# A change to a kernel

A Trainium2 kernel in raw Bass. Each change is traced through the code before it is run; then its result is given, and at the end why.

## The inputs

From the reference program:

~~~python
kernel_name = 'mk_seq_postln_d1_jaxref_r8_44db34'
~~~

The reference program's inputs, by name, type and shape:

~~~text
L0_attn_hidden_states: float32 [2, 1024, 512]
L0_attn_up_w: float32 [128, 512]
L0_attn_gate_w: float32 [128, 512]
L0_attn_local_point: float32 [128]
L0_attn_local_approx_output: float32 [512, 128]
L0_attn_fuse_weight: float32 [512, 128, 6]
L0_attn_discount_factor: float32 [6]
L0_attn_ffn_gate_w: float32 [1248, 512]
L0_attn_ffn_up_w: float32 [1248, 512]
L0_attn_ffn_down_w: float32 [512, 1248]
L0_ffn_c1_w: float32 [16, 512]
L0_ffn_c2_w: float32 [1792, 16]
L0_ffn_w1: float32 [1792, 512]
L0_ffn_w2t: float32 [1792, 512]
~~~

## The kernel

This version passes the check below. Parts that the changes do not touch are left out, as marked.

~~~python
from contextlib import ExitStack, contextmanager
import concourse.bass as bass
from concourse import mybir
F32 = mybir.dt.float32
F16 = mybir.dt.float16
BF16 = mybir.dt.bfloat16
I32 = mybir.dt.int32
U8 = mybir.dt.uint8
ALU = mybir.AluOpType
ACT = mybir.ActivationFunctionType
AX = mybir.AxisListType
P = 128
TOKENS, H, S, G = 2048, 512, 128, 6
F1, F2, RANK, SPARSITY = 1248, 1792, 16, 32
THD, EPS = 2.5, 1e-5
KC = H // P
GT = 512
GROUPS = TOKENS // GT
TPG = GT // P
# ... lines 20 to 35 left out
TERMS = G + 1
RING = 3
XT_AT = W2_AT
FUSE_AT = XT_AT + 2 * KC * GT
UG_AT = FUSE_AT + (TERMS + 1) * H
TERM_AT = UG_AT + KC * 2 * S
UNUSED_AT = TERM_AT + TERMS * GT
assert UNUSED_AT + TPG * H <= W1_AT - W1_SLOT
TOP = 13
# ... lines 45 to 52 stand in the diff
        self.engine, self.sem, self.base, self.n = engine, sem, 0, 0
    def did(self, instruction):
        instruction.then_inc(self.sem, 1)
        self.n += 1
    def settle(self):
        self.engine.wait_ge(self.sem, self.base + self.n)
# ... lines 59 to 66 left out
def program(nc, x, x_t, ug_t, point, discount, fuse_t, w1_all, c1_rep, c2_rep, w2_all, consts, out):
    ctx = ExitStack()
    with ctx:
        def sb(name, shape, dt):
            return ctx.enter_context(nc.sbuf_tensor(name, shape, dt))
        def sem(name):
            return ctx.enter_context(nc.semaphore(name))
# ... lines 74 to 76 left out
        xs = sb("xs", [P, GROUPS * 2 * KC * GT], F16)
        work = sb("work", [P, 2 * 3072], F16)
        work32 = work[:, :].bitcast(F32)
        c2_stack = sb("c2_stack", [P, F2], BF16)
        c1_parts = sb("c1_parts", [P, 2 * KC * P], F16)
# ... lines 82 to 85 left out
        point_sb = sb("point_sb", [P, 1], F32)
        disc_sb = sb("disc_sb", [P, G], F32)
# ... lines 88 to 91 left out
        ident32 = const_sb[:, 4 + SPARSITY:4 + SPARSITY + P]
        x_part, peak = sc[:, 0:4], sc[:, 5:8]
        w2_part_max = sc[:, 0:5]
        w_part = sc[:, 8:12]
        x_exp, x_scale, x_inv = sc[:, 16:20], sc[:, 20:24], sc[:, 24:28]
# ... lines 97 to 100 left out
        factor = sc[:, 53:53 + G]
        c1_part, c1_spare, c1_exp, c1_scale, c1_inv = [sc[:, i:i + 1] for i in range(59, 64)]
# ... lines 103 to 105 left out
        t_part = small[:, 0:4]
        t_exp, t_scale, t_inv, t_in = small[:, 8:12], small[:, 12:16], small[:, 16:20], small[:, 20:24]
        f_part, f_max, f_exp, f_scale, f_inv = small[:, 24:27], small[:, 27:28], small[:, 28:29], small[:, 29:30], small[:, 30:31]
        fuse_scale = small[:, 31:31 + TERMS]
        u_max, d_max, d_two, k_two, factor_max, silu_first = [small[:, i:i + 1] for i in range(38, 44)]
        def words(at, n):
            return big32[:, at:at + n]
        xt = [words(XT_AT + i * KC * GT, KC * GT) for i in range(2)]
        fuse_raw = [words(FUSE_AT + (m + 1) * H, H) for m in range(TERMS)]
        ug = words(UG_AT, KC * 2 * S)
        def fuse_part(m, part):
            at = 2 * (FUSE_AT + m * H) + part * H
            return big16[:, at:at + H]
        def term_part(m, part, a=0, n=GT):
            at = 2 * (TERM_AT + m * GT) + part * GT + a
# ... lines 121 to 127 stand in the diff
            at = 2 * W1_AT + k * 2 * H + part * H
            return lambda a, n: big16[:, bass.ds(s * (2 * W1_SLOT) + (at + a), n)]
        def w2_part(c, k, part):
            at = 2 * W2_AT + k * 2 * H + part * H
            return lambda a, n: big16[:, bass.ds(c * (2 * W2_SLOT) + (at + a), n)]
        def x_part16(g, part, kc, a=0, n=GT):
            return xs[:, bass.ds(g * (2 * KC * GT) + ((part * KC + kc) * GT + a), n)]
        act32 = [work32[:, j * GT:(j + 1) * GT] for j in range(2)]
        def act_part(pair, j, part, a=0, n=GT):
            return work[:, bass.ds((pair % 2) * (4 * GT) + (4 * GT + (2 * j + part) * GT + a), n)]
        def spare_x(g, a, n):
            return xs[:, g * 2 * KC * GT + a:g * 2 * KC * GT + a + n]
        c2_raw = spare_x(GROUPS - 2, 0, 2 * F2).bitcast(F32)
        c1_raw = spare_x(GROUPS - 1, 0, 2 * KC * P).bitcast(F32)
        c2_round = spare_x(GROUPS - 1, 2 * KC * P, F2).bitcast(BF16)
# ... lines 143 to 155 left out
        mask = big16[:, mask_at:mask_at + TPG * 2 * P].bitcast(BF16)
        def bank(name):
            return ctx.enter_context(nc.psum_tensor(name, [P, 512], F32))
        pa, pb, pick_a, pick_b = bank("pa"), bank("pb"), bank("pick_a"), bank("pick_b")
        acc = [bank(f"acc{t}") for t in range(TPG)]
# ... lines 161 to 175 stand in the diff
        factor_ready, fuse_hi, u_copied, xhi_ready = sem("factor_ready"), sem("fuse_hi"), sem("u_copied"), sem("xhi_ready")
        term_hi, c2_cast = sem("term_hi"), sem("c2_cast")
        point_negated = sem("point_negated")
        sum_copied, rows_started = sem("sum_copied"), sem("rows_started")
        silu_ready, act_hi = sem("silu_ready"), sem("act_hi")
        w1_hi, w2_hi = sem("w1_hi"), sem("w2_hi")
        x1_hi, x1t_copied, c1_hi = sem("x1_hi"), sem("x1t_copied"), sem("c1_hi")
        act_lo, peak_ready, term_lo = sem("act_lo"), sem("peak_ready"), sem("term_lo")
        fuse_lo = sem("fuse_lo")
        vstep = sem("vstep")
        delta_ready, terms_ready, banks_added = sem("delta_ready"), sem("terms_ready"), sem("banks_added")
        term_scaled, fuse_scaled, c2_rest = sem("term_scaled"), sem("fuse_scaled"), sem("c2_rest")
        max_part, x_scaled, w_scaled, xlo_ready = sem("max_part"), sem("x_scaled"), sem("w_scaled"), sem("xlo_ready")
        w1_lo, w2_lo, swiglu_ready = sem("w1_lo"), sem("w2_lo"), sem("swiglu_ready")
        x1_ready, x1_lo, z_stacked, score_used = sem("x1_ready"), sem("x1_lo"), sem("z_stacked"), sem("score_used")
        c1_scaled, c1_lo = sem("c1_scaled"), sem("c1_lo")
        f_scaled, t_scaled = sem("f_scaled"), sem("t_scaled")
        c2_stacked, mask_ready, rows_out = sem("c2_stacked"), sem("mask_ready"), sem("rows_out")
# ... lines 194 to 201 left out
        act_passed, vector_passed, tensor_passed = sem("act_passed"), sem("vector_passed"), sem("tensor_passed")
        FUSE_LOADS = ((0, 3), (3, 6), (6, TERMS))
        def u_bank(g):
            return (pa, pick_a)[g % 2]
        def delta_bank(g):
            return (pb, pick_b)[g % 2]
        def apart(engine, passed):
            engine.sem_inc(passed, 1)
        block = ctx.enter_context(nc.Block())
# ... lines 211 to 221 stand in the diff
            for dst, src in ((point_sb[:, :], point), (disc_sb[:, :], discount)):
                sp.dma_start(dst, src).then_inc(vectors_in, 16)
# ... lines 224 to 231 stand in the diff
            half = C1 // 2 * W1_SLOT
            def load_w1(i):
                sp.dma_start(w1_raw[:, i * half:(i + 1) * half], w1_all[:, i * half:(i + 1) * half]).then_inc(w1_in[i], 16)
            load_w1(0)
            for g in (2, 3):
                sp.wait_ge(delta_pre_ready, g - 1)
                sp.wait_ge(xlo_ready, g - 1)
                load_xt(g)
# ... lines 240 to 242 left out
            sp.wait_ge(rows_started, GROUPS * TPG)
            for i, (c0, c1) in enumerate(W2_PIECES):
                if c0 == 0:
                    sp.wait_ge(xlo_ready, GROUPS)
                if c1 == C2:
                    sp.wait_ge(w1_lo, 3 * C1)
                sp.dma_start(w2_raw[:, c0 * W2_SLOT:c1 * W2_SLOT], w2_all[:, c0 * W2_SLOT:c1 * W2_SLOT]).then_inc(w2_in[i], 16)
            for g in range(GROUPS - 1):
                sp.wait_ge(rows_out, TPG * (g + 1))
                sp.dma_start(out[g * GT:(g + 1) * GT, :].rearrange("(t p) m -> p t m", p=P),
                             rows[:, g * TPG:(g + 1) * TPG, :]).then_inc(out_done, 16)
            for t in range(TPG):
                tile = (GROUPS - 1) * TPG + t
                sp.wait_ge(rows_out, tile + 1)
                sp.dma_start(out[tile * P:(tile + 1) * P, :], rows[:, tile, :]).then_inc(out_done, 16)
            sp.wait_ge(out_done, 16 * (GROUPS - 1 + TPG))
        @block.tensor
        def _(pe):
            def split_product(dst, weights, g, stop=True):
                apart(pe, tensor_passed)
                for kc in range(KC):
                    for wp, xp in ((0, 0), (0, 1), (1, 0)):
                        mm = nc.tensor.matmul(dst[:, :], weights(wp)(kc * P, P), x_part16(g, xp, kc),
                                              start=(kc == 0 and wp == xp), stop=(stop and kc == KC - 1 and wp == 1))
                return mm
            def second_product(pair, j, weights, first, last, done=None, free=None):
                for t in range(TPG):
                    if free is not None:
                        pe.wait_ge(banks_added, free(t))
                    if t == 0 or free is not None:
                        apart(pe, tensor_passed)
                    for ap, wp in ((0, 0), (0, 1), (1, 0)):
                        mm = nc.tensor.matmul(acc[t][:, :], act_part(pair, j, ap, t * P, P), weights(wp)(0, H),
                                              start=(first and ap == wp), stop=(last and ap == 1))
# ... lines 277 to 311 stand in the diff
                    if g == 0:
                        pe.wait_ge(fuse_lo, m + 1)
                    for t in range(TPG):
                        if m == 0 and g:
                            pe.wait_ge(sum_copied, (g - 1) * TPG + t + 1)
                        for tp, fp in ((0, 0), (0, 1), (1, 0)):
                            mm = nc.tensor.matmul(acc[t][:, :], term_part(m, tp, t * P, P), fuse_part(m, fp),
                                                  start=(m == 0 and tp == fp), stop=(m == G and tp == 1))
                        if m == G:
# ... lines 321 to 330 stand in the diff
                    up_and_delta(g + 1)
                taylor(g)
            def transposes(tile, dst, free):
                pe.wait_ge(x1_lo, tile + 1)
                pe.wait_ge(score_used, free)
                for part in range(2):
                    for kc in range(KC):
                        mm = nc.tensor.transpose(dst[:, :].bitcast(F16)[:, part * H + kc * P:part * H + (kc + 1) * P],
                                                 x1_part[part][:, kc * P:(kc + 1) * P], ident16[:, :])
                mm.then_inc(x1t_ready, 1)
            def z_product(tile, g, t, dst, free):
                pe.wait_ge(score_used, free)
                pe.wait_ge(x1t_copied, tile + 1)
                for kc in range(KC):
                    for wp, xp in ((0, 0), (0, 1), (1, 0)):
                        mm = nc.tensor.matmul(dst[:, 0:P], c1_parts[:, (wp * KC + kc) * P:(wp * KC + kc + 1) * P],
                                              x_part16(g, xp, kc, t * P, P),
                                              start=(kc == 0 and wp == xp), stop=(kc == KC - 1 and wp == 1))
                mm.then_inc(z_ready, 1)
            def scores(tile, k, dst):
                pe.wait_ge(z_stacked, tile + 1)
                nc.tensor.matmul(dst[:, 0:PICK_COLS], z_stack, c2_stack[:, k * PICK_COLS:(k + 1) * PICK_COLS],
                                 start=True, stop=True).then_inc(score_ready, 1)
            def unit1(g, u, tile=None, start=False, converted=False, after_gate=None):
                for j in range(2):
# ... lines 356 to 361 left out
                    split_product(pa, lambda part: w1_part(s, 0, part), g).then_inc(gate_ready, 1)
# ... lines 363 to 372 left out
                    split_product(pb, lambda part: w1_part(s, 1, part), g).then_inc(up_ready, 1)
                    if tile is not None:
                        if j == 1:
                            pe.wait_ge(score_used, tile * PICKS + (PICKS + 2))
                        scores(tile, 2 * j + 1, pick_b)
            def down(g, u, kind, tile=None):
                before = g * U1 + u - 1
                for j in range(2):
# ... lines 381 to 384 left out
                    second_product(before, j, lambda part: w1_part(slot, 2, part), first, last,
                                   done=down_ready if last else None,
                                   free=(lambda t: added(1, g - 1, t)) if first else None)
                    if tile is not None:
                        if j == 0:
                            transposes(tile, pick_a, tile * PICKS + 3)
                        else:
                            z_product(tile, g - 1, u - 1, pick_b, tile * PICKS + 4)
# ... lines 393 to 401 left out
            pe.wait_ge(u_copied, GROUPS)
            pe.wait_ge(delta_ready, GROUPS)
            for u in range(U1):
                unit1(0, u, start=(u == 0), converted=True,
                      after_gate=(lambda: peaks(PEAK_W2, [w_part[:, 2:3]], pick_b)) if u == U1 - 1 else None)
# ... lines 407 to 421 left out
            def second2(g, u, kind, after_first):
                before = g * U2 + u - 1
                for j in range(2):
# ... lines 425 to 427 left out
                    second_product(before + GROUPS * U1, j, lambda part: w2_part(c, 1, part), first, last,
# ... lines 429 to 432 left out
            def hidden(dst, c, g, unit, j):
                apart(pe, tensor_passed)
                split_product(dst, lambda part: w2_part(c, 0, part), g, stop=False)
                if j == 0:
                    pe.wait_ge(mask_ready, unit + 1)
                for t in range(TPG):
                    mm = nc.tensor.matmul(dst[:, t * P:(t + 1) * P], mask[:, (t * 2 + j) * P:(t * 2 + j + 1) * P],
                                          lower16, start=False, stop=(t == TPG - 1))
                mm.then_inc(hid_ready, 1)
            def unit2(g, u, after_first, after_hidden, after_third, kind, start=False, by_tile=False):
                for j, dst in enumerate((pa, pb)):
# ... lines 444 to 446 left out
                    hidden(dst, u * 2 + j, g, g * U2 + u, j)
                    (after_first, after_hidden)[j]()
                if kind == "phase 1":
                    before = GROUPS * U1 - 1
                    for j in range(2):
                        pe.wait_ge(act_lo, before * 2 + j + 1)
                        second_product(before, j, lambda part: w1_part(1 - j, 2, part), False, j == 1,
# ... lines 454 to 474 left out
            def z2(tile):
                return lambda: z_product(tile, GROUPS - 1, tile - (GROUPS - 1) * TPG, pick_b, tile * PICKS + 4)
# ... lines 477 to 498 left out
            for t in range(TPG):
                for j in range(2):
                    for ap, wp in ((0, 0), (0, 1), (1, 0)):
                        mm = nc.tensor.matmul(acc[t][:, :], act_part(before + GROUPS * U1, j, ap, t * P, P),
                                              w2_part(C2 - 2 + j, 1, wp)(0, H), start=False, stop=(j == 1 and ap == 1))
                mm.then_inc(sparse_ready, 1)
        @block.scalar
        def _(act):
            act.wait_ge(vectors_in, 16 * 2)
# ... lines 508 to 511 left out
                act.activation(fuse_part(m, 0), fuse_raw[m], ACT.Copy, scale=fuse_scale[:, m:m + 1]).then_inc(fuse_hi, 1)
            def x_hi(g, i):
                act.wait_ge(x_scaled, g + 1)
                act.activation(xs[:, bass.ds(g * (2 * KC * GT), KC * GT)], xt[i], ACT.Copy,
                               scale=x_scale[:, bass.ds(g, 1)]).then_inc(xhi_ready, 1)
            def make_delta(g):
# ... lines 518 to 526 stand in the diff
                    if g:
                        act.wait_ge(rows_started, (g - 1) * TPG + t + 1)
                    act.activation(taylor_sum[t], acc[t][:, :], ACT.Copy, scale=t_inv[:, g:g + 1]).then_inc(sum_copied, 1)
            def terms_high(g):
                act.wait_ge(u_ready, g + 1)
                act.wait_ge(term_scaled, g + 1)
                if g:
                    act.wait_ge(term_lo, g * TERMS + 1 - RING)
                act.activation(term[g * TERMS % RING], u_bank(g)[:, :], ACT.Copy, scale=t_in[:, g:g + 1]).then_inc(u_copied, 1)
                for m in range(TERMS):
                    n = g * TERMS + m
                    if m:
                        act.wait_ge(terms_ready, g * G + m)
                    else:
                        act.wait_ge(u_copied, g + 1)
                    if g and m < G:
                        act.wait_ge(term_used, (g - 1) * G + m + 1)
                    elif g:
                        act.wait_ge(taylor_ready, g * TPG)
# ... lines 546 to 551 stand in the diff
                        act.wait_ge(c2_rest, 1)
                        act.activation(c2_round, c2_raw, ACT.Copy).then_inc(c2_cast, 1)
                    if g == 3 and m == 2:
                        copy_sums(2)
                    if g == 3 and m == 4:
                        act.wait_ge(c2_stacked, 1)
                        x_hi(2, 0)
                    if g == 3 and m == 5:
                        x_hi(3, 1)
# ... lines 561 to 565 left out
                            act.wait_ge(w1_lo, 3 * (d - 1) + k + 1)
                        act.activation(w1_part(s, k, 0)(0, H), w1_raw[:, s * W1_SLOT + k * H:s * W1_SLOT + (k + 1) * H],
                                       ACT.Copy, scale=w_scale[:, 0:1]).then_inc(w1_hi, 1)
            make_delta(0)
            act.wait_ge(fuse_scaled, 1)
# ... lines 571 to 577 stand in the diff
            act.wait_ge(c1_scaled, 1)
            act.activation(c1_parts[:, 0:KC * P], c1_raw, ACT.Copy, scale=c1_scale).then_inc(c1_hi, 1)
            act.wait_ge(c2_in, 16)
            act.activation(c2_round, c2_raw, ACT.Copy).then_inc(c2_cast, 1)
            copy_sums(1)
# ... lines 583 to 614 left out
            def x1t_copy(g, t, src):
                act.wait_ge(x1t_ready, g * TPG + (t + 1))
                apart(act, act_passed)
                dst = xs[:, bass.ds(g * (2 * KC * GT), 2 * KC * GT)].rearrange("p (k t) -> p k t", k=2 * KC)
                act.activation(dst[:, :, bass.ds(t * P, P)], src[:, :].bitcast(F16).rearrange("p (k t) -> p k t", k=2 * KC),
# ... lines 620 to 628 left out
            def prepare(u):
                def go(at, j):
                    if at == 0:
                        if (u, j) in W1_BEFORE_UP:
                            w1_high(*W1_BEFORE_UP[u, j])
                    elif (u, j) in W1_AFTER_UP:
                        w1_high(*W1_AFTER_UP[u, j])
                    elif (u, j) == (0, 1):
                        copy_sums(3)
                    if u == U1 - 1:
                        prepare_w2(2 * j + at)
# ... lines 640 to 644 left out
            swiglu(1, 0, slots=lambda at, j: prepare_w2(4 + 2 * j + at))
# ... lines 646 to 652 left out
            def hidden(g, u, high=None, copy=None):
                for j in range(2):
# ... lines 655 to 658 left out
                    act.activation(act32[j], (pa, pb)[j][:, :], ACT.Relu, scale=HID_SCALE)
                    act.activation(act_part(GROUPS * U1 + g * U2 + u, j, 0), (pa, pb)[j][:, :], ACT.Relu,
# ... lines 661 to 678 left out
        def _(pool):
# ... lines 680 to 682 left out
            def terms_low(g):
                for m in range(TERMS):
                    n = g * TERMS + m
                    pool.wait_ge(term_hi, n + 1)
                    nc.gpsimd.tensor_tensor(term_part(m, 1), term[n % RING], term_part(m, 0), ALU.subtract).then_inc(term_lo, 1)
# ... lines 688 to 704 left out
        def _(dve):
            v = nc.vector
            steps = Steps(dve, vstep)
            step, settle = steps.did, steps.settle
# ... lines 709 to 711 left out
            def power_scales(m, e, s, inv, signal):
                m, e, s, inv = (a.bitcast(I32) for a in (m, e, s, inv))
                step(v.tensor_scalar(e, m, 0x7F800000, None, ALU.bitwise_and))
                settle()
                step(v.tensor_scalar(e, e, float((127 - 40) << 23), float((127 + 40) << 23), ALU.max, ALU.min))
                settle()
                step(v.tensor_scalar(inv, e, float(-(TOP << 23)), None, ALU.add))
                v.tensor_scalar(s, e, -1.0, float((254 + TOP) << 23), ALU.mult, ALU.add).then_inc(signal, 1)
            def take_tile(tile, t, scalar):
# ... lines 721 to 729 stand in the diff
                step(v.tensor_copy(ident16[:, :], ident32))
                step(v.tensor_copy(rev16[:, :], rev32))
            def rest_c2():
                dve.wait_ge(c2_cast, 1)
                v.scalar_tensor_tensor(out=c2_raw, in0=c2_round, scalar=c2_later, in1=c2_raw,
                                       op0=ALU.mult, op1=ALU.add).then_inc(c2_rest, 1)
            def stack_c2():
                dve.wait_ge(c2_cast, 2)
                v.scalar_tensor_tensor(out=c2_stack[:, :], in0=c2_round, scalar=c2_last, in1=c2_raw,
                                       op0=ALU.mult, op1=ALU.add).then_inc(c2_stacked, 1)
            def w1_max(i):
                dve.wait_ge(w1_in[i // 3], 16)
                at = (i // 3 * 5 + i % 3 * 2) * W1_SLOT
                n = (1 if i % 3 == 2 else 2) * W1_SLOT
                step(v.tensor_reduce(w1_part_max[:, i:i + 1], w1_raw[:, at:at + n], axis=AX.X, op=ALU.max,
                                     apply_absolute_value=True))
            def w1_low(d0, d1):
                for d in range(d0, d1):
                    s = C1 - 1 - d
                    for k in range(3):
                        dve.wait_ge(w1_hi, 3 * d + k + 1)
                        v.scalar_tensor_tensor(out=w1_part(s, k, 1)(0, H), in0=w1_raw[:, s * W1_SLOT + k * H:s * W1_SLOT + (k + 1) * H],
# ... lines 752 to 758 stand in the diff
                dve.wait_ge(x_scaled, GROUPS)
                settle()
                step(v.tensor_scalar(gate_out, x_inv, w_inv[:, 0:1], None, ALU.mult))
                step(v.tensor_scalar(up_out, x_scale, w_scale[:, 0:1], 2.0 ** -59, ALU.mult, ALU.mult))
                settle()
                step(v.scalar_tensor_tensor(out=spare, in0=gate_out, scalar=2.0 ** 59, in1=gate_out, op0=ALU.mult, op1=ALU.mult))
                settle()
                step(v.tensor_scalar(down_out, spare, w_inv[:, 0:1], None, ALU.mult))
                settle()
            def fuse_max(i):
                m0, m1 = FUSE_LOADS[i]
                dve.wait_ge(fuse_in[i], 16)
                step(v.tensor_reduce(f_part[:, i:i + 1], words(FUSE_AT + (m0 + 1) * H, (m1 - m0) * H), axis=AX.X, op=ALU.max,
                                     apply_absolute_value=True))
            def scale_fuse():
                dve.wait_ge(factor_ready, 1)
                step(v.tensor_reduce(factor_max, factor, axis=AX.X, op=ALU.max))
                settle()
                step(v.tensor_reduce(f_max, f_part, axis=AX.X, op=ALU.max))
                settle()
                step(v.scalar_tensor_tensor(out=f_max, in0=factor_max, scalar=1.0, in1=f_max, op0=ALU.max, op1=ALU.mult))
                settle()
                power_scales(f_max, f_exp, f_scale, f_inv, f_scaled)
                dve.wait_ge(f_scaled, 1)
# ... lines 783 to 793 stand in the diff
                dve.wait_ge(u_ready, g + 1)
                step(v.tensor_reduce(u_max, u_bank(g)[:, :], axis=AX.X, op=ALU.max, apply_absolute_value=True))
# ... lines 796 to 802 stand in the diff
                step(v.tensor_tensor(d_two, d_max, d_max, ALU.mult))
                settle()
                step(v.tensor_tensor(k_two, k_two, k_two, ALU.mult))
                step(v.tensor_tensor(d_two, d_two, d_two, ALU.mult))
                settle()
                step(v.scalar_tensor_tensor(out=d_two, in0=d_two, scalar=1.0, in1=k_two, op0=ALU.max, op1=ALU.mult))
                settle()
# ... lines 810 to 821 stand in the diff
                for m in range(1, TERMS):
                    n = g * TERMS + m
                    if m == 1:
                        dve.wait_ge(u_copied, g + 1)
                    else:
                        dve.wait_ge(terms_ready, g * G + m - 1)
# ... lines 828 to 835 stand in the diff
                    else:
                        between_terms(g, m)
            def fuse_low(m):
                dve.wait_ge(fuse_hi, m + 1)
                v.scalar_tensor_tensor(out=fuse_part(m, 1), in0=fuse_raw[m], scalar=fuse_scale[:, m:m + 1], in1=fuse_part(m, 0),
                                       op0=ALU.mult, op1=ALU.subtract).then_inc(fuse_lo, 1)
            def between_terms(g, m):
# ... lines 843 to 850 stand in the diff
                    rest_c2()
                elif g == 2 and m == 4:
                    w1_max(2)
                elif g == 3 and m == 2:
                    stack_c2()
                elif g == 3 and m in (3, 4, 5):
                    w1_max(m)
            def x_low(g):
                dve.wait_ge(xhi_ready, g + 1)
                lo = xs[:, ((g * 2 + 1) * KC) * GT:((g * 2 + 2) * KC) * GT]
                hi = xs[:, (g * 2 * KC) * GT:((g * 2 + 1) * KC) * GT]
# ... lines 862 to 880 stand in the diff
                if g == 0:
# ... lines 882 to 899 stand in the diff
            scale_phase1_sums()
            w1_low(0, W1_BEFORE)
            def swiglu(g, u, j):
                n = g * C1 + u * 2 + j
                dve.wait_ge(up_ready, n + 1)
                dve.wait_ge(silu_ready, n + 1)
                v.scalar_tensor_tensor(out=act32[j], in0=pb[:, :], scalar=up_out[:, bass.ds(g, 1)], in1=act32[j],
                                       op0=ALU.mult, op1=ALU.mult).then_inc(swiglu_ready, 1)
# ... lines 908 to 913 left out
            def moments(g, phase, tiles=range(TPG)):
# ... lines 915 to 918 left out
                settle()
# ... lines 920 to 922 left out
            def normalise(g, signal, tiles=range(TPG)):
                at = slice(tiles[0], tiles[-1] + 1)
                ve_, y_, ya_ = ve[:, at], y[:, at], ya[:, at]
                settle()
                step(v.tensor_scalar(ve_, mv[:, at, 1], EPS, None, ALU.add))
                settle()
                step(v.tensor_scalar(ya_.bitcast(I32), ve_.bitcast(I32), 1, None, ALU.logical_shift_right))
                settle()
                step(v.tensor_scalar(y_.bitcast(I32), ya_.bitcast(I32), -1.0, float(0x5F3759DF), ALU.mult, ALU.add))
                settle()
                for _ in range(NEWTON):
                    step(v.scalar_tensor_tensor(out=ya_, in0=y_, scalar=-0.5, in1=y_, op0=ALU.mult, op1=ALU.mult))
                    settle()
                    step(v.tensor_tensor(ya_, ya_, ve_, ALU.mult))
                    settle()
                    step(v.scalar_tensor_tensor(out=y_, in0=ya_, scalar=1.5, in1=y_, op0=ALU.add, op1=ALU.mult))
                    settle()
                for t in tiles:
                    v.tensor_scalar(row(g, t), row(g, t), mv[:, t, 0:1], y[:, t:t + 1],
                                    ALU.subtract, ALU.mult).then_inc(signal, 1)
            NEWTON = 3
            NORM_STEPS = 2 * TPG + 3 + 3 * NEWTON
            def x1_low(tile):
                dve.wait_ge(x1_hi, tile + 1)
                v.scalar_tensor_tensor(out=x1_part[1], in0=rows[:, bass.ds(tile, 1), :].rearrange("p a m -> p (a m)"),
                                       scalar=X1_SCALE, in1=x1_part[0], op0=ALU.mult, op1=ALU.subtract).then_inc(x1_lo, 1)
            def stack_z(tile, src):
                dve.wait_ge(z_ready, tile + 1)
                z = src[:, 0:P]
                step(v.tensor_copy(z_hi, z))
                settle()
                step(v.scalar_tensor_tensor(out=z_rest, in0=z_hi, scalar=z_later, in1=z, op0=ALU.mult, op1=ALU.add))
                settle()
                step(v.tensor_copy(z_mid, z_rest))
                settle()
                v.scalar_tensor_tensor(out=z_stack, in0=z_mid, scalar=z_last, in1=z_rest,
                                       op0=ALU.mult, op1=ALU.add).then_inc(z_stacked, 1)
            Z_STEPS, PICK_STEPS = 3, 3
            def pick(tile, k, src):
                q = tile * PICKS + k
                b = k % 2
                s = src[:, 0:PICK_COLS].rearrange("p (b j) -> p b j", j=SPARSITY)
# ... lines 965 to 967 left out
                step(v.tensor_reduce(block_max[b], s, axis=AX.X, op=ALU.max))
                settle()
                v.tensor_tensor(h, s, block_max[b].unsqueeze(2).broadcast_to([P, PB, SPARSITY]), ALU.is_equal).then_inc(score_used, 1)
                dve.wait_ge(score_used, PICKS + q + 1)
                step(v.tensor_tensor(r, h, rev16[:, :].unsqueeze(1).broadcast_to([P, PB, SPARSITY]), ALU.mult))
                settle()
                step(v.tensor_reduce(winner[:, bass.ds(tile, 1), k * PB:(k + 1) * PB].rearrange("p a b -> p (a b)"), r,
                                     axis=AX.X, op=ALU.max))
            def w2_low(c0, c1):
                dve.wait_ge(w_scaled, 2)
                with dve.Fori(c0, c1) as c:
                    for k in range(2):
                        dve.wait_ge(w2_hi, c * 2 + (k + 1))
                        v.scalar_tensor_tensor(out=w2_part(c, k, 1)(0, H), in0=big32[:, bass.ds(c * W2_SLOT + (W2_AT + W2_SHIFT + k * H), H)],
                                               scalar=w_scale[:, 1:2], in1=w2_part(c, k, 0)(0, H),
                                               op0=ALU.mult, op1=ALU.subtract).then_inc(w2_lo, 1)
            def w2_max(i):
                dve.wait_ge(w2_in[i], 16)
                c0, c1 = W2_PIECES[i]
                step(v.tensor_reduce(w2_part_max[:, i:i + 1], w2_raw[:, c0 * W2_SLOT:c1 * W2_SLOT], axis=AX.X,
                                     op=ALU.max, apply_absolute_value=True))
            def w2_peak():
                settle()
                v.tensor_reduce(w_part[:, 2:3], w2_part_max, axis=AX.X, op=ALU.max).then_inc(max_part, 1)
# ... lines 992 to 1120 left out
        for at, cut in ((0, piece // 3), (2, piece % 3)):
# ... lines 1122 to 1126 left out
def kernel(L0_attn_hidden_states, L0_attn_up_w, L0_attn_gate_w, L0_attn_local_point, L0_attn_local_approx_output,
# ... lines 1128 to 1134 left out
    X = a(L0_attn_hidden_states).reshape(TOKENS, H)
# ... lines 1136 to 1146 left out
    ug = np.concatenate([a(L0_attn_up_w), a(L0_attn_gate_w)], axis=0)
# ... lines 1148 to 1162 left out
    args = [nc.dram_tensor(f"in_{k}", arrays[k].shape, F32, kind="ExternalInput").ap() for k in INPUTS]
    args.append(nc.dram_tensor("out_0", (TOKENS, H), F32, kind="ExternalOutput").ap())
# ... lines 1165 to 1167 left out
~~~

## The check

Each version is built for the chip and then run in the instruction-level simulator with its race detector on. The run must end, and the outputs must be finite and agree with the reference within bounds. A version can fail by a data race, a semaphore race, a deadlock, NaN or inf, wrong values, a read of memory that it has not written, or a refusal by the build. The simulator fills memory that was never written with NaN and refuses most reads of bytes that still belong to an earlier tile. The race detector takes semaphore waits and drains, with what follows from them, as order. Queue order serves between TensorE's matmuls and transposes, except in the row-tile case below; on another engine it does not order a compute instruction's write after an earlier compute instruction's read, whatever the distance. It also counts as data races, when nothing orders them, two engines on one PSUM bank and 32-partition quadrant, reads included; two matmuls from different row tiles of one tiling mode into one bank and quadrant; and two Pool instructions in which different Q7 cores both read or both write the same 16 partitions, the cores being counted from each operand's start partition. A wait on an engine's compute instruction covers its earlier compute instructions. Most reads of SBUF or PSUM bytes last written under another tensor's name are refused, padding included.

## Change 1, to the kernel above

~~~diff
--- before.py
+++ after.py
@@ -45,8 +45,8 @@
 X1_SCALE = 2.0 ** 9
 HID_SCALE = 2.0 ** -17
 CONST_COLS = 4 + SPARSITY + P
-PEAK_PARTS = (2, 5, 7, 9, 10, 11)
-PEAK_W1, PEAK_W2 = GROUPS, GROUPS + 1
+PEAK_PARTS = (2, 3, 5, 7, 9, 10, 11)
+PEAK_X1, PEAK_W1, PEAK_W2 = 2, GROUPS + 1, GROUPS + 2
 LOWER = 2.0 ** 34
 class Steps:
     def __init__(self, engine, sem):
@@ -121,7 +121,7 @@
             return big16[:, at:at + n]
         taylor_sum = [words(UNUSED_AT + t * H, H) for t in range(TPG)]
         term = [work32[:, i * GT:(i + 1) * GT] for i in range(RING)]
-        delta, keep, delta_keep = [work32[:, (RING + i) * GT:(RING + i + 1) * GT] for i in range(3)]
+        delta_size = work32[:, RING * GT:(RING + 1) * GT]
         w1_raw = words(W1_AT - W1_SLOT, C1 * W1_SLOT)
         w2_raw = words(W2_AT + W2_SHIFT, C2 * W2_SLOT)
         def w1_part(s, k, part):
@@ -161,15 +161,14 @@
         pick_bank = [pick_a, pick_b]
         fuse_in = [sem(f"fuse_in{i}") for i in range(3)]
         vectors_in, const_in, small_in, c2_in = [sem(n) for n in ("vectors_in", "const_in", "small_in", "c2_in")]
-        first_in = [sem(f"first_in{kc}") for kc in range(KC)]
-        second_in = [sem(f"second_in{kc}") for kc in range(KC)]
-        xt_in = [sem("xt_in0"), sem("xt_in1")]
+        ug_in = [sem(f"ug_in{kc}") for kc in range(KC)]
+        xt_in = [[sem(f"xt_in{g}_{kc}") for kc in range(KC)] for g in range(GROUPS)]
         rows_in = [sem(f"rows_in{g}") for g in range(GROUPS)]
         w1_in = [sem("w1_in0"), sem("w1_in1")]
         w2_in = [sem(f"w2_in{i}") for i in range(5)]
         out_done = sem("out_done")
         u_ready, delta_pre_ready, taylor_ready = sem("u_ready"), sem("delta_pre_ready"), sem("taylor_ready")
-        term_used = sem("term_used")
+        term_used, delta_sized = sem("term_used"), sem("delta_sized")
         gate_ready, up_ready, down_ready = sem("gate_ready"), sem("up_ready"), sem("down_ready")
         x1t_ready, z_ready, score_ready = sem("x1t_ready"), sem("z_ready"), sem("score_ready")
         hid_ready, sparse_ready = sem("hid_ready"), sem("sparse_ready")
@@ -211,11 +210,11 @@
         @block.sync
         def _(sp):
             for kc in range(KC):
-                sp.dma_start(ug[:, kc * 2 * S:(kc + 1) * 2 * S], ug_t[:, kc * 2 * S:(kc + 1) * 2 * S]).then_inc(first_in[kc], 16)
-                sp.dma_start(xt[0][:, kc * GT:(kc + 1) * GT], x_t[:, kc, 0:GT]).then_inc(first_in[kc], 16)
+                sp.dma_start(ug[:, kc * 2 * S:(kc + 1) * 2 * S], ug_t[:, kc * 2 * S:(kc + 1) * 2 * S]).then_inc(ug_in[kc], 16)
+                sp.dma_start(xt[0][:, kc * GT:(kc + 1) * GT], x_t[:, kc, 0:GT]).then_inc(xt_in[0][kc], 16)
             def load_xt(g):
-                sp.dma_start(xt[g % 2].rearrange("p (k t) -> p k t", k=KC),
-                             x_t[:, :, g * GT:(g + 1) * GT]).then_inc(xt_in[g % 2], 16)
+                for kc in range(KC):
+                    sp.dma_start(xt[g % 2][:, kc * GT:(kc + 1) * GT], x_t[:, kc, g * GT:(g + 1) * GT]).then_inc(xt_in[g][kc], 16)
             def load_rows(g):
                 sp.dma_start(rows[:, g * TPG:(g + 1) * TPG, :],
                              x[g * GT:(g + 1) * GT, :].rearrange("(t p) m -> p t m", p=P)).then_inc(rows_in[g], 16)
@@ -224,8 +223,7 @@
             for i, (m0, m1) in enumerate(FUSE_LOADS):
                 sp.dma_start(words(FUSE_AT + (m0 + 1) * H, (m1 - m0) * H), fuse_t[:, m0 * H:m1 * H]).then_inc(fuse_in[i], 16)
             sp.dma_start(const_sb[:, :], consts).then_inc(const_in, 16)
-            for kc in range(KC):
-                sp.dma_start(xt[1][:, kc * GT:(kc + 1) * GT], x_t[:, kc, GT:2 * GT]).then_inc(second_in[kc], 16)
+            load_xt(1)
             sp.dma_start(c1_raw, c1_rep).then_inc(small_in, 16)
             sp.dma_start(c2_raw, c2_rep).then_inc(c2_in, 16)
             load_rows(0)
@@ -277,35 +275,43 @@
                     if done is not None:
                         mm.then_inc(done, 1)
             ug_v = ug.rearrange("p (k s) -> p k s", k=KC)
-            def peaks(i, parts, dst):
+            def peaks(i, parts, dst, at=0):
                 pe.wait_ge(max_part, PEAK_PARTS[i])
                 if i == 0:
                     pe.wait_ge(const_in, 16)
                 for c, part in enumerate(parts):
-                    mm = nc.tensor.matmul(dst[:, c * P:(c + 1) * P], part.broadcast_to([P, P]), ident32, start=True, stop=True)
+                    mm = nc.tensor.matmul(dst[:, (at + c) * P:(at + c + 1) * P], part.broadcast_to([P, P]), ident32, start=True, stop=True)
                 mm.then_inc(peak_ready, 1)
-            def group_peaks(g):
-                pe.wait_ge(delta_ready, g + 1)
-                parts = [x_part[:, g:g + 1], t_part[:, g:g + 1]]
-                if g == 1:
-                    parts.append(c1_part)
-                peaks(g, parts, delta_bank(g))
+            def group_peaks(g, m):
+                if m == 5:
+                    pe.wait_ge(terms_ready, (g + 1) * G)
+                if m == 5 and g == 0:
+                    peaks(1, [t_part[:, 1:2]], delta_bank(0))
+                elif m == 5 and g + 1 < GROUPS:
+                    peaks(g + 2, [x_part[:, g + 1:g + 2], t_part[:, g + 1:g + 2]], delta_bank(g))
+                elif m == 5:
+                    peaks(PEAK_W1, [w_part[:, 0:1]], pb)
+                elif m == G and g == 0:
+                    peaks(PEAK_X1, [x_part[:, 1:2], c1_part], delta_bank(0), 1)
             def up_and_delta(g):
                 if g >= 2:
-                    pe.wait_ge(xt_in[g % 2], 16)
-                    pe.wait_ge(u_copied, g - 1)
-                    pe.wait_ge(delta_ready, g - 1)
+                    pe.wait_ge(terms_ready, (g - 1) * G)
                 for dst, col, done in ((u_bank(g), 0, u_ready), (delta_bank(g), S, delta_pre_ready)):
+                    if col and g >= 2:
+                        pe.wait_ge(t_scaled, g)
+                        pe.wait_ge(x_scaled, g)
+                        pe.wait_ge(c1_scaled, 1)
                     for kc in range(KC):
                         if g == 0 and col == 0:
-                            pe.wait_ge(first_in[kc], 32)
-                        if g == 1 and col == 0:
-                            pe.wait_ge(second_in[kc], 16)
+                            pe.wait_ge(ug_in[kc], 16)
+                        if col == 0:
+                            pe.wait_ge(xt_in[g][kc], 16)
                         mm = nc.tensor.matmul(dst[:, :], ug_v[:, kc, col:col + S], xt[g % 2][:, kc * GT:(kc + 1) * GT],
                                               start=(kc == 0), stop=(kc == KC - 1))
                     mm.then_inc(done, 1)
                     if col == 0 and g == 1:
-                        group_peaks(0)
+                        pe.wait_ge(delta_ready, 1)
+                        peaks(0, [x_part[:, 0:1], t_part[:, 0:1]], acc[TPG - 1])
             def taylor(g):
                 for m in range(TERMS):
                     pe.wait_ge(term_lo, g * TERMS + m + 1)
@@ -321,10 +327,7 @@
                             mm.then_inc(taylor_ready, 1)
                     if m < G:
                         mm.then_inc(term_used, 1)
-                    if g + 1 < GROUPS and m == (4 if g == 2 else G):
-                        group_peaks(g + 1)
-                    if g == 3 and m == 5:
-                        peaks(PEAK_W1, [w_part[:, 0:1]], pick_b)
+                    group_peaks(g, m)
             up_and_delta(0)
             for g in range(GROUPS):
                 if g + 1 < GROUPS:
@@ -518,9 +521,12 @@
                 act.wait_ge(delta_pre_ready, g + 1)
                 if g == 0:
                     act.wait_ge(point_negated, 1)
-                else:
+                act.activation(delta_bank(g)[:, :], delta_bank(g)[:, :], ACT.Identity, bias=point_sb[:, 0:1]).then_inc(delta_ready, 1)
+            def size_delta(g):
+                act.wait_ge(delta_ready, g + 1)
+                if g:
                     act.wait_ge(terms_ready, g * G)
-                act.activation(delta, delta_bank(g)[:, :], ACT.Identity, bias=point_sb[:, 0:1]).then_inc(delta_ready, 1)
+                act.activation(delta_size, delta_bank(g)[:, :], ACT.Abs).then_inc(delta_sized, 1)
             def copy_sums(g):
                 for t in range(TPG):
                     act.wait_ge(taylor_ready, g * TPG + t + 1)
@@ -546,6 +552,10 @@
                     act.activation(term_part(m, 0), term[n % RING], ACT.Copy).then_inc(term_hi, 1)
                     if g == 0 and m < G:
                         fuse_high(m + 1)
+                    if m == 1:
+                        size_delta(g)
+                    if g == 0 and m == 4:
+                        x_hi(0, 0)
                     if g == 1 and m == 1:
                         x_hi(1, 1)
                     if g == 2 and m == 5:
@@ -571,7 +581,6 @@
             fuse_high(0)
             terms_high(0)
             make_delta(1)
-            x_hi(0, 0)
             copy_sums(0)
             terms_high(1)
             make_delta(2)
@@ -721,9 +730,9 @@
                 r = rows[:, bass.ds(tile, 1), :].rearrange("p a m -> p (a m)")
                 v.scalar_tensor_tensor(out=r, in0=acc[t][:, :], scalar=scalar, in1=r,
                                        op0=ALU.mult, op1=ALU.add).then_inc(banks_added, 1)
-            def peaks(i, n, src):
+            def peaks(i, n, src, at=0):
                 dve.wait_ge(peak_ready, i + 1)
-                step(v.tensor_reduce(peak[:, 0:n], src[:, 0:n * P].rearrange("p (n k) -> p n k", n=n), axis=AX.X, op=ALU.max))
+                step(v.tensor_reduce(peak[:, 0:n], src[:, at * P:(at + n) * P].rearrange("p (n k) -> p n k", n=n), axis=AX.X, op=ALU.max))
                 settle()
             def small_constants():
                 dve.wait_ge(const_in, 16)
@@ -752,7 +761,7 @@
                                                scalar=w_scale[:, 0:1], in1=w1_part(s, k, 0)(0, H),
                                                op0=ALU.mult, op1=ALU.subtract).then_inc(w1_lo, 1)
             def scale_phase1():
-                peaks(PEAK_W1, 1, pick_b)
+                peaks(PEAK_W1, 1, pb)
                 power_scales(peak[:, 0:1], w_exp[:, 0:1], w_scale[:, 0:1], w_inv[:, 0:1], w_scaled)
             def scale_phase1_sums():
                 dve.wait_ge(w_scaled, 1)
@@ -783,11 +792,8 @@
                 step(v.tensor_copy(fuse_scale[:, 0:1], f_scale))
                 v.tensor_scalar(fuse_scale[:, 1:TERMS], factor, f_scale, None, ALU.mult).then_inc(fuse_scaled, 1)
             def x_max(g):
-                if g < 2:
-                    for kc in range(KC):
-                        dve.wait_ge(*((first_in[kc], 32), (second_in[kc], 16))[g])
-                else:
-                    dve.wait_ge(xt_in[g % 2], 16)
+                for kc in range(KC):
+                    dve.wait_ge(xt_in[g][kc], 16)
                 v.tensor_reduce(x_part[:, g:g + 1], xt[g % 2], axis=AX.X, op=ALU.max,
                                 apply_absolute_value=True).then_inc(max_part, 1)
             def measure(g):
@@ -796,7 +802,7 @@
                 if g == 0:
                     fuse_max(1)
                 dve.wait_ge(delta_ready, g + 1)
-                step(v.tensor_reduce(d_max, delta, axis=AX.X, op=ALU.max, apply_absolute_value=True))
+                step(v.tensor_reduce(d_max, delta_bank(g)[:, :], axis=AX.X, op=ALU.max, apply_absolute_value=True))
             def bound_terms(g):
                 settle()
                 step(v.tensor_scalar(k_two, d_max, THD, 1.0, ALU.min, ALU.max))
@@ -810,12 +816,16 @@
                 step(v.scalar_tensor_tensor(out=d_two, in0=d_two, scalar=f_inv, in1=u_max, op0=ALU.mult, op1=ALU.mult))
                 settle()
                 v.tensor_copy(t_part[:, g:g + 1], d_two).then_inc(max_part, 1)
-                step(v.scalar_tensor_tensor(out=keep, in0=delta, scalar=-THD, in1=delta, op0=ALU.is_ge, op1=ALU.mult))
-                settle()
-                step(v.scalar_tensor_tensor(out=delta_keep, in0=delta, scalar=THD, in1=keep, op0=ALU.is_le, op1=ALU.mult))
+            def keep_delta(g):
+                dve.wait_ge(delta_sized, g + 1)
+                step(v.scalar_tensor_tensor(out=u_bank(g)[:, :], in0=delta_size, scalar=THD, in1=delta_bank(g)[:, :],
+                                            op0=ALU.is_le, op1=ALU.mult))
             def scale_terms(g):
-                peaks(g, 3 if g == 1 else 2, delta_bank(g))
-                power_scales(peak[:, 1:2], t_exp[:, g:g + 1], t_scale[:, g:g + 1], t_inv[:, g:g + 1], t_scaled)
+                if g == 1:
+                    peaks(1, 1, delta_bank(0))
+                else:
+                    peaks(g + 1 if g else 0, 2, delta_bank(g - 1) if g else acc[TPG - 1])
+                power_scales(peak[:, 0:1] if g == 1 else peak[:, 1:2], t_exp[:, g:g + 1], t_scale[:, g:g + 1], t_inv[:, g:g + 1], t_scaled)
                 dve.wait_ge(t_scaled, g + 1)
                 v.tensor_tensor(t_in[:, g:g + 1], t_scale[:, g:g + 1], f_inv, ALU.mult).then_inc(term_scaled, 1)
             def make_terms(g):
@@ -828,8 +838,9 @@
                     if n >= RING:
                         dve.wait_ge(term_lo, n + 1 - RING)
                     if m == 5:
+                        keep_delta(g)
                         settle()
-                    v.tensor_tensor(term[n % RING], term[(n - 1) % RING], delta_keep if m >= 5 else delta,
+                    v.tensor_tensor(term[n % RING], term[(n - 1) % RING], (u_bank if m >= 5 else delta_bank)(g)[:, :],
                                     ALU.mult).then_inc(terms_ready, 1)
                     if g == 0:
                         fuse_low(m)
@@ -843,8 +854,8 @@
                 if g == 1:
                     if m == 2:
                         x_low(1)
-                    elif m == 3:
-                        scale_c1()
+                    elif m == 4:
+                        w1_max(0)
                     elif m == 6:
                         low_c1()
                 elif g == 2 and m == 2:
@@ -862,19 +873,16 @@
                 v.scalar_tensor_tensor(out=lo, in0=xt[g % 2], scalar=x_scale[:, g:g + 1], in1=hi,
                                        op0=ALU.mult, op1=ALU.subtract).then_inc(xlo_ready, 1)
             def scale_c1():
-                power_scales(peak[:, 2:3], c1_exp, c1_scale, c1_inv, c1_scaled)
+                power_scales(peak[:, 1:2], c1_exp, c1_scale, c1_inv, c1_scaled)
             def low_c1():
                 dve.wait_ge(c1_hi, 1)
                 v.scalar_tensor_tensor(out=c1_parts[:, KC * P:2 * KC * P], in0=c1_raw, scalar=c1_scale,
                                        in1=c1_parts[:, 0:KC * P], op0=ALU.mult, op1=ALU.subtract).then_inc(c1_lo, 1)
+            dve.wait_ge(vectors_in, 16 * 2)
+            v.tensor_scalar(point_sb[:, 0:1], point_sb[:, 0:1], -1.0, None, ALU.mult).then_inc(point_negated, 1)
+            x_max(0)
+            fuse_max(0)
             for g in range(GROUPS):
-                if g == 0:
-                    dve.wait_ge(vectors_in, 16 * 2)
-                    v.tensor_scalar(point_sb[:, 0:1], point_sb[:, 0:1], -1.0, None, ALU.mult).then_inc(point_negated, 1)
-                    x_max(0)
-                    fuse_max(0)
-                if g == 1:
-                    x_low(0)
                 if g >= 2:
                     x_max(g)
                 measure(g)
@@ -882,18 +890,24 @@
                     fuse_max(2)
                     scale_fuse()
                 bound_terms(g)
-                if g in (1, 2):
-                    w1_max(g - 1)
-                scale_terms(g)
-                power_scales(peak[:, 0:1], x_exp[:, g:g + 1], x_scale[:, g:g + 1], x_inv[:, g:g + 1], x_scaled)
-                if g == 0:
-                    fuse_low(0)
-                make_terms(g)
-                if g == 0:
+                if g == 1:
                     x_max(1)
                     small_constants()
                     dve.wait_ge(small_in, 16)
                     v.tensor_reduce(c1_part, c1_raw, axis=AX.X, op=ALU.max, apply_absolute_value=True).then_inc(max_part, 1)
+                if g == 2:
+                    w1_max(1)
+                scale_terms(g)
+                if g == 1:
+                    peaks(PEAK_X1, 2, delta_bank(0), 1)
+                power_scales(peak[:, 0:1], x_exp[:, g:g + 1], x_scale[:, g:g + 1], x_inv[:, g:g + 1], x_scaled)
+                if g == 0:
+                    fuse_low(0)
+                if g == 1:
+                    scale_c1()
+                make_terms(g)
+                if g == 0:
+                    x_low(0)
             settle()
             v.tensor_reduce(w_part[:, 0:1], w1_part_max, axis=AX.X, op=ALU.max).then_inc(max_part, 1)
             scale_phase1()
~~~

### Trace

1. Hunks in diff order.
- `PEAK_PARTS` gets seven thresholds, with indices `PEAK_X1` = 2, `PEAK_W1` = 5, `PEAK_W2` = 6.
- The SBUF tiles `delta`, `keep`, `delta_keep` go; `delta_size` takes one 512-word slot of `work32`.
- Semaphores: `ug_in`, `xt_in[g][kc]` and `delta_sized` replace `first_in`, `second_in` and the two `xt_in`.
- SP loads use the new semaphores.
- PE: `peaks` gets `at`; `group_peaks(g, m)` runs inside `taylor`; `up_and_delta` gets other waits; index 0 peaks go to `acc[3]`.
- ACT: `make_delta` writes in place in PSUM; `size_delta` is new and runs at m == 1; `x_hi(0, 0)` moves to m == 4.
- DVE: `peaks` gets `at`; W1 peak moves to `pb`; `x_max`, `measure`, `keep_delta`, `scale_terms`, `make_terms`, `between_terms` and the group loop change.

2. Does the `max_part` order agree with the thresholds? DVE order: x0 = 1, t0 = 2, t1 = 3, x1 = 4, c1 = 5, x2 = 6, t2 = 7, x3 = 8, t3 = 9, W1 = 10, W2 = 11. The uses are index 0→2, 1→3, 2→5, 3→7, 4→9, 5→10, 6→11. All agree.

3. Loads: each `xt_in[g][kc]` gets one increment of 16, and both PE and `x_max(g)` wait for 16 on each of the four. `ug_in[kc]` also gets 16. SP reloads of `xt` for g = 2, 3 keep their waits `delta_pre_ready, g - 1` and `xlo_ready, g - 1`. `xlo_ready` follows `x_max` and x_hi through `x_scaled` and `xhi_ready`. This closes.

4. Could the new order hang? PE `taylor(0)` at m = 5 waits `terms_ready` 6 and `max_part` 3. DVE after `make_terms(0)` runs `x_low(0)`, which waits `xhi_ready` 1. ACT issues `x_hi(0, 0)` at m = 4 of `terms_high(0)`, with `x_scaled` 1 already given. `measure(1)` needs `delta_ready` 2, from `make_delta(1)`, whose matmuls come before `taylor(0)`. At m = 6 PE needs `max_part` 5, which DVE reaches with no PE help. `up_and_delta(2)` needs `t_scaled` 2, `x_scaled` 2 and `c1_scaled` 1, all after index 1 and index 2 peaks. No cycle in the first trips. For g = 1, m = 5, PE needs t2 = 7, fed by `up_and_delta(2)` issued before `taylor(1)`. The last trip needs `max_part` 10. No cycle shows.

5. Operand legality: `make_delta` writes F32 into an F32 bank. `keep_delta` has one PSUM input (`delta_bank`) and one SBUF input (`delta_size`); the term product likewise. The Trainium skill's page on PSUM allows VectorE only one tensor input from PSUM, and this holds. `delta_size` is written by `size_delta` before DVE waits on `delta_sized`, under the same tensor `work`.

6. Values: `|delta| <= THD` times delta equals the old two-sided mask. `keep_delta` overwrites `u_bank(g)` after `u_copied`, and a `settle()` precedes term 5. This closes.

7. Index 0 peaks in `acc[3]`: DVE reads them in `scale_terms(0)`. The first Taylor matmul waits `term_lo` 1, which follows `term_hi`, `u_copied` and `term_scaled`, hence that read. Ordered.

8. Now the delta bank is read by two engines. ACT, at m = 1: term copy, for g = 0 `fuse_high(2)`, then `size_delta(g)` with `act.activation(delta_size, delta_bank(g)[:, :], ACT.Abs)`. DVE, in `make_terms`: `v.tensor_tensor(term[n % RING], term[(n - 1) % RING], ... delta_bank ...)` for m = 1 to 4. Is term 2 ordered against the Abs read? For g = 0, both follow `terms_ready` 1. Term 2 waits `terms_ready` 1, no `term_lo` as n = 2 < 3, and stands after `fuse_low(1)`, which waits `fuse_hi` 2. That count comes from `fuse_high(1)`, issued at ACT's m = 0, before `size_delta(0)`. The only wait on `delta_sized` stands at m = 5. In the other direction, `size_delta(0)` waits `delta_ready` 1 and does not wait for term 2. So both read `pb`, all 128 partitions, unordered.

9. Is a middle trip closed? At g = 1, term 2 has n = 9 and waits `terms_ready` 7 and `term_lo` 7. The latter belongs to group 0's last term. `size_delta(1)` waits `terms_ready` 6, already met. `x_low(1)` after term 2 waits `xhi_ready` 2, issued after `size_delta(1)`, so it guards only from term 3 on. Term 2 against the Abs read on `pick_b` stays open. At g = 3, term 2 has n = 23 and waits `term_lo` 21, again the previous group's last; `size_delta(3)` is open against it. The skill's PSUM page counts ScalarE and VectorE reads of one bank and quadrant as a collision, even reads against reads.

10. A second place on `pb`: at g = 0, PE m = 5 writes columns 0:128 (index 1). At m = 6 it writes columns 128:384 (index 2), waiting only `max_part` 5. DVE reaches `max_part` 5 with the c1 reduction and only then runs `peaks(1, 1, delta_bank(0))`, reading columns 0:128. Nothing makes PE's index 2 write wait for that read, and the read waits only `peak_ready` 2. Disjoint columns do not help: same bank, same quadrants. This is a second unordered pair.

11. Other bank reuse: `up_and_delta(g)` for g ≥ 2 waits `terms_ready, (g - 1) * G` before writing `u_bank`, which covers group g-2's mask reads. Its delta half waits `t_scaled` and `x_scaled`, hence the peak reads. W1's peak in `pb` waits `max_part` 10, after the index 4 read. These close.

12. Weighing: counts, loads and values hold, and no cycle shows. The first fault met is the ACT Abs read beside DVE's term 2 on `pb` in group 0, missing an order on any schedule; the PE write beside DVE's peak read in `pb` follows. The forecast is a PSUM bank conflict reported as a data race.

Verdict before the run: it fails with a data race (chance of passing: 4 in 100).

### Result

The version failed with a data race.

~~~text
PsumBankConflict: PSUM bank conflict (core 0): Activation READ(pb) and the earlier DVE READ(pb) both use PSUM bank 1, partitions 0-31, and nothing orders them: the earlier instruction is DVE instruction #37 and engine Activation is only synchronized with DVE instructions through #36.
Prior Instruction I-6874 : DVE TensorTensor wait:S[terms_ready]>=1 out=[dt.float32@work_set+1024:[[3072, 128], [1, 512]]] in=[dt.float32@work_set+512:[[3072, 128], [1, 512]], dt.float32@pb_set:[[512, 128], [1, 512]]] op=AluOpType.mult  update:S[terms_ready]++1
Current Instruction I-5539 : ACT Activation wait:S[delta_ready]>=1 out=[dt.float32@work_set+1536:[[3072, 128], [1, 512]]] in=[dt.float32@pb_set:[[512, 128], [1, 512]], 0, 1, 0] func=ActivationFunctionType.Abs  update:S[delta_sized]++1
Prior Instruction Traceback:
  File
~~~

## Trying a fix

Step 8 found it: DVE #37 is term 2 reading `pb`, and Activation, synchronized through #36, runs the Abs read beside it. Term 2 must wait for `delta_sized` in every group, covering step 9; step 10's index 2 write must wait for `t_scaled` 2.

~~~diff
--- before.py
+++ after.py
@@ -293,4 +293,5 @@
                     peaks(PEAK_W1, [w_part[:, 0:1]], pb)
                 elif m == G and g == 0:
+                    pe.wait_ge(t_scaled, 2)
                     peaks(PEAK_X1, [x_part[:, 1:2], c1_part], delta_bank(0), 1)
             def up_and_delta(g):
@@ -838,4 +839,6 @@
                     if n >= RING:
                         dve.wait_ge(term_lo, n + 1 - RING)
+                    if m == 2:
+                        dve.wait_ge(delta_sized, g + 1)
                     if m == 5:
                         keep_delta(g)
~~~

The Abs read follows term 1 through `terms_ready` and now precedes term 2, so the bank readers alternate. `t_scaled` 2 follows DVE's settled index 1 read and needs only `peak_ready` 2, so PE can wait there. ACT reaches `size_delta(g)` with nothing later than term 1 of its group, apart from a likely wait of `fuse_high(2)` on `fuse_low(1)`, which also precedes term 2. A deadlock looks unlikely; a race resting on left-out lines remains possible. Chance of passing: 84 in 100.

The patched version passed the check.

The run found no race and no deadlock; the patched version was not run on a chip, and no run tested either hunk alone. The patch cures both faults. Both uses of "must" are too strong: an earlier Abs, or another bank, would also do. "Needs only `peak_ready` 2" omits DVE's earlier `dve.wait_ge(small_in, 16)`. The wait in `fuse_high(2)` stands in left-out lines and was guessed.

## Why change 1 failed

Two engines on one PSUM bank and 32-partition quadrant need an order between them, reads and disjoint columns included; the check states this, and the Trainium skill's PSUM page gives it for the chip. Before the change ACT alone read the delta product in PSUM, and DVE's terms 1 to 4 read its copy `delta` in SBUF. The three peak columns that indices 1 and 2 now share came from one `peaks` call, which DVE read after all its writes.

A run on a chip could go wrong: the PSUM page reports a collision error for ScalarE-read with VectorE-read on one bank and quadrant, with mostly wrong data, when the reads overlap in time. This kernel was not run on one.

The trace in hindsight. The forecast before the run of change 1 was right, and step 8 decided it. Step 9's waits hold for the groups that it names, and g = 2 is open in the same way: its term 2 has n = 16 and waits `terms_ready` 13 and `term_lo` 14, which belongs to group 1. Step 4 is wrong to put `t_scaled` 2 after the index 2 peaks: `scale_terms(1)` raises it after the index 1 read and before the index 2 read, and the patch's wait on PE would deadlock otherwise.

Step 10's fault holds by the code, but the failing run stopped before it, and the patched version orders it without a run having shown it. The pass bears out step 4's absence of a hang and step 6's values: the patch only adds waits and changes no arithmetic.

To carry over. When a change adds or moves accesses to a PSUM bank, check every pair of accesses by different engines to one bank and 32-partition quadrant for an order, reads against reads and disjoint columns included.
